# A change to a kernel

A Trainium2 kernel in raw Bass. Each change is traced through the code before it is run; then its result is given, and at the end why.

## The inputs

From the reference program:

~~~python
kernel_name = 'mk_decoder_preln_d2_seqx_r8_4beb38'
~~~

The reference program's inputs, by name, type and shape:

~~~text
x: float32 [4, 256, 256]
ctx_512: float32 [4, 1601, 64]
L0_attn_Wk: float32 [256, 256]
L0_attn_Wv: float32 [256, 256]
L0_attn_Wr: float32 [256, 256]
L0_attn_Wo: float32 [256, 256]
L0_attn_time_decay: float32 [16, 16]
L0_attn_time_first: float32 [16, 16]
L0_xattn_Wq: float32 [2048, 256]
L0_xattn_w_kc_q: float32 [16, 128, 192]
L0_xattn_w_kc_kv: float32 [16, 128, 64]
L0_xattn_W_qr: float32 [16, 192, 64]
L0_xattn_W_kr: float32 [16, 64, 64]
L0_xattn_Wo: float32 [256, 2048]
L0_ffn_gate_weight: float32 [8, 256]
L0_ffn_w1: float32 [8, 256, 256]
L0_ffn_w2: float32 [8, 256, 256]
L1_attn_w_qkv: float32 [3072, 256]
L1_attn_w_o: float32 [256, 2048]
L1_attn_qn_g: float32 [128]
L1_attn_qn_b: float32 [128]
L1_attn_kn_g: float32 [128]
L1_attn_kn_b: float32 [128]
L1_xattn_Wq: float32 [256, 256]
L1_xattn_Wkv_expand: float32 [512, 64]
L1_xattn_Wout: float32 [256, 256]
L1_ffn_router_w: float32 [16, 256]
L1_ffn_router_bias: float32 [16]
L1_ffn_Wu: float32 [16, 256, 128]
L1_ffn_Wg: float32 [16, 256, 128]
L1_ffn_Wd: float32 [16, 128, 256]
L1_ffn_Su: float32 [1, 256, 256]
L1_ffn_Sg: float32 [1, 256, 256]
L1_ffn_Sd: float32 [1, 256, 256]
~~~

## The kernel

This version passes the check below. Parts that the changes do not touch are left out, as marked.

~~~python
from contextlib import ExitStack
import numpy as np
import concourse.bass as bass
from concourse import mybir
P = 128
F32 = mybir.dt.float32
F32R = mybir.dt.float32r
BF16 = mybir.dt.bfloat16
U32 = mybir.dt.uint32
IndirectOffsetOnAxis = bass.IndirectOffsetOnAxis
ALU = mybir.AluOpType
ACT = mybir.ActivationFunctionType
AX = mybir.AxisListType.X
LN_EPS = 1e-5
B, T, C = 4, 256, 256
NT = B * T // P
KC = C // P
HALF = 512
L = 1601
LT = (L + P - 1) // P
LREST = L - (LT - 1) * P
D = 64
H = 16
PAIRS = H // 2
QW = 192
# ... lines 26 to 31 left out
TILES1 = (2 * B * T + E1 * (P - 1)) // P
# ... lines 33 to 60 left out
def decoder(nc, x, ctx_512, L0_attn_Wk, L0_attn_Wv, L0_attn_Wr, L0_attn_Wo, L0_attn_time_decay, L0_attn_time_first,
# ... lines 62 to 66 left out
    with ExitStack() as ctx:
        base = [nc.sbuf_base]
        def sb(name, shape, dt=F32):
            return ctx.enter_context(nc.sbuf_tensor(name, shape, dt))
        def sem(name):
            return ctx.enter_context(nc.semaphore(name))
        X = sb("X", [P, NT, C])
# ... lines 74 to 81 left out
        def at(name, offset, shape, dt=F32):
# ... lines 83 to 89 left out
        PS = ctx.enter_context(nc.psum_tensor("PS", [P, 8 * 512], F32))
        r_nat = at("r_nat", 112672, [P, 4, KC, C])
        r_wt = at("r_wt", 120864, [P, 4, KC, C])
        r_w = at("r_w", 0, [P, KC, B * T])
        r_wv = at("r_wv", 8192, [P, KC, B * T])
        r_sig = at("r_sig", 16384, [P, KC, B * T])
        r_num = at("r_num", 24576, [P, KC, B * T])
        r_den = at("r_den", 32768, [P, KC, B * T])
        r_decay = at("r_decay", 40960, [P, KC, B * T])
        r_ones = at("r_ones", 49152, [P, B * T])
# ... lines 100 to 102 left out
        KVR = at("KVR", 91168, [P, B, LT, D])
        U = at("U", 184576, [P, PAIRS, C])
        cosk = at("cosk", 192768, [P, LT, D])
        sink = at("sink", 196096, [P, LT, D])
        DUP = at("DUP", 192768, [P, LT, 2 * D])
        kt1 = at("kt1", 120864, [P, LT, D])
        kt2 = at("kt2", 124192, [P, LT, D])
# ... lines 110 to 116 left out
        W2E = at("W2E", 45056, [P, PAIRS, QW + 32])
# ... lines 118 to 120 left out
        W2 = at("W2", 104480, [P, PAIRS, 2, 256])
# ... lines 122 to 126 left out
        QALL = at("QALL", 0, [P, PAIRS, B, 2, T], F32R)
        z_w = [[at(f"z_w{p}{i}", 8192 * (p or PAIRS - 1) + 3072 * i, [P, KC, 3 * P], F32R) for i in range(2)] for p in range(PAIRS)]
        z_HTh, z_HTl = at("z_HTh", 176384, [P, 2, KC, HALF], F32R), at("z_HTl", 168192, [P, 2, KC, HALF], F32R)
        KH = [at("KH0", 65536, [P, L + 1], F32R), at("KH1", 78400, [P, L + 1], F32R)]
# ... lines 131 to 136 left out
        pm = [at(f"pm{i}", 143392 + 128 * i, [P, 2, 2, 4]) for i in range(2)]
        nm = [at(f"nm{i}", 143456 + 32 * i, [P, 4]) for i in range(2)]
        CTX = at("CTX", 151744, [P, PAIRS, B * T])
# ... lines 140 to 154 left out
        xs0 = nc.dram_tensor("slot_rows_3", [SLOTS0, C], F32, kind="Internal").ap()
        ys0 = nc.dram_tensor("slot_results_3", [SLOTS0, C], F32, kind="Internal").ap()
# ... lines 157 to 166 left out
        QKT = at("QKT", 0, [P, 20, B * T])
# ... lines 168 to 197 left out
        y_latT = at("y_latT", 138240, [D, B, T])
        y_hm = at("y_hm", 142336, [P, 2])
        y_kr = at("y_kr", 86016, [P, KC, B * T])
        y_km = [at("y_km0", 94208, [P, 2, B * T]), at("y_km1", 18432, [P, 2, B * T])]
        y_q = at("y_q", 143360, [P, KC, B * T])
        PAD = 32
        y_v = at("y_v", 184576, [P, B, 2, H, PAD])
        y_ax = [at("y_ax0", 176384, [P, 2, B * T]), at("y_ax1", 151552, [P, 2, B * T])]
# ... lines 206 to 240 left out
        e_hs = at("e_hs", 102400, [P, 2, B * T])
# ... lines 242 to 249 left out
        xs1 = nc.dram_tensor("token_rows_6", [B * T, C], F32, kind="Internal").ap()
        ys1 = nc.dram_tensor("tile_results_6", [TILES1 * P, C], F32, kind="Internal").ap()
# ... lines 252 to 255 left out
        banks = PsumBanks(PS, filled, emptied)
# ... lines 257 to 299 left out
        stored = sem("output_stored")
        phase_ended = sem("phase_ended")
        var_ready = sem("variances_ready")
        std_ready = sem("deviations_ready")
        hstd_ready = sem("head_deviations_ready")
        hn_ready = sem("normalised_tiles")
        dve_step = sem("dve_step")
        act_step = sem("act_step")
        pool_step = sem("pool_step")
        ones_set = sem("ones_set")
        guard_set = sem("variance_guard_set")
        w_exp = sem("rwkv_exp_ready")
        decay_exp = sem("decay_exp_ready")
        rw_ready = sem("rwkv_mixed")
        w2_cleared = sem("folded_weights_cleared")
        decay_set = sem("decays_ready")
        scan_step = sem("decayed_sums_ready")
        eps_added = sem("denominators_guarded")
        gated = sem("numerators_gated")
        q_high = sem("query_high_parts")
        dup_ready = sem("kv_duplicated")
        kt_full = sem("keys_turned")
        kh_ready = sem("key_high_parts")
        kl_ready = sem("key_low_parts")
        rows_set = sem("key_pads_set")
# ... lines 325 to 330 stand in the diff
        st_full = sem("turned_scores_filled")
        p_ready = sem("weights_exponentiated")
        ctx_part = sem("context_chunks_added")
        ctx_read = sem("context_moved_out")
        acc_step = sem("weights_added_by_pool")
        sum_full = sem("weight_sums_filled")
        norm_done = sem("context_normalised")
        mask_ready = sem("expert_choice_ready")
        e_shift = sem("logits_shifted")
        e_exp = sem("logits_exponentiated")
        comb_ready = sem("combine_ready")
        sq_ready = sem("squares_ready")
        m_part = sem("rotated_parts")
        m_sum = sem("rotated_summed")
        qk_ready = sem("rotated_ready")
        sh_ready = sem("scores_shifted")
        si_ready = sem("sums_inverted")
        sn_ready = sem("softmax_ready")
        mask_set = sem("causal_mask_ready")
        tables_ready = sem("head_rotation_tables_ready")
        m_scaled = sem("rotated_scaled")
# ... lines 352 to 390 stand in the diff
            return w[:, e, :] if len(w.shape) == 3 else w[:, e, :, :].rearrange("p k i -> p (k i)")
        A_UNITS = [(b, g, st) for b in range(B) for g in range(HKV) for st in range(2)]
        Y_UNITS = [(b, ct, hg, st) for ct in range(KC) for b in range(B) for hg in range(2) for st in range(2)]
        def heads_in_bank(tag, unit):
            return 2 if tag == "y" else 4 // (unit[-1] + 1)
        ctx.enter_context(nc.allow_non_contiguous_dma(reason="small strided loads"))
        block = ctx.enter_context(nc.Block())
        def ended(eng, n):
            eng.drain().then_inc(phase_ended, 1)
            eng.wait_ge(phase_ended, 4 * n)
        @block.tensor
        def _(pe):
            def begin(key, by):
                ps = banks.claim(key, by)
                if banks.earlier(key) is not None:
                    pe.wait_ge(*banks.emptied(banks.earlier(key)))
                return ps
            def mm(o, a, b, start=True, stop=True, **kw):
                return nc.tensor.matmul(o, a, b, start=start, stop=stop, **kw)
            def turn(key, by, parts):
                ps = begin(key, by)
                c = 0
                for a in parts:
                    r, w = a.shape
                    last = nc.tensor.transpose(ps[0:w, c:c + r], a, ident[0:r, 0:r])
# ... lines 416 to 427 left out
            def chan_product(k, key, by, w, half):
                ps = begin(key, by)
                for kc in range(KC):
                    last = mm(ps, w(kc), HT[k][:, kc, half * HALF:(half + 1) * HALF], kc == 0, kc == KC - 1)
                last.then_inc(filled, 1)
            def split_product(o, parts):
                for i, (ah, al, bh, bl) in enumerate(parts):
                    mm(o, ah, bh, i == 0, False)
                    mm(o, ah, bl, False, False)
                    last = mm(o, al, bh, False, i == len(parts) - 1)
                return last
            def out_product(key, pairs):
                ps = begin(key, "dve")
                for i, (a, b) in enumerate(pairs):
                    last = mm(ps[:, 0:C], a, b, i == 0, i == len(pairs) - 1)
# ... lines 443 to 460 left out
            for h in range(H):
                ps = begin(("w1", h), "act")
                for kc in range(KC):
                    last = mm(ps[:, kc * QW:(kc + 1) * QW], x_wq[:, h, kc * P:(kc + 1) * P], x_kcq[:, h, :])
# ... lines 465 to 473 left out
            for g in range(4):
                ps = begin(("w2t", g), "act")
                for i in range(2):
                    for s in range(2):
                        h = 4 * g + 2 * i + s
                        last = mm(ps[s * D:(s + 1) * D, i * QW:(i + 1) * QW], WkrT[:, h * D:(h + 1) * D], WqrT[:, h * QW:(h + 1) * QW])
# ... lines 480 to 482 left out
            for g in range(4):
                ps = begin(("u", g), "act")
                for i in range(2):
                    for s in range(2):
                        h = 4 * g + 2 * i + s
                        last = mm(ps[s * D:(s + 1) * D, i * C:(i + 1) * C], x_kckv[:, h, :], x_woT[:, h, :])
# ... lines 489 to 493 left out
            for p in range(PAIRS):
                ps = begin(("w2", p), "act")
                for c, (whole, rest) in enumerate(((0, P), (QW // 2, 32))):
                    o = 256 * c
                    nc.tensor.transpose(ps[:, o:o + P], W2E[:, p, whole:whole + P], ident[:, :])
                    for s in range(2):
                        rows = slice(s * D, (s + 1) * D)
                        last = mm(ps[rows, o + P + s * D:o + P + (s + 1) * D], W2E[rows, p, rest:rest + D], ident[rows, rows])
# ... lines 502 to 505 left out
                p, half = n // 2, n % 2
                pe.wait_ge(w1_split, p + 1)
                for j in range(3):
                    ps = begin(("z", p, half, j), "dve")
                    wh, wl = (w[:, :, j * P:(j + 1) * P] for w in z_w[p])
                    split_product(ps, [(wh[:, kc, :], wl[:, kc, :], z_HTh[:, half, kc, :], z_HTl[:, half, kc, :])
                                       for kc in range(KC)]).then_inc(filled, 1)
            def q_job(n):
                p, half, s = n // 2, n % 2, n % 2
                pe.wait_ge(*banks.emptied(("z", p, half, 2)))
                ps = begin(("q", p, half), "dve")
                for c, r in enumerate((zc, zs)):
                    mm(ps[0:64, :], W2[:, p, c, 0:64], r[:, s, 0, :], c == 0, False, skip_group_check=True)
                    mm(ps[64:128, :], W2[:, p, c, 64:128], r[:, s, 1, :], c == 0, False, skip_group_check=True)
                for c, r in enumerate((zc, zs)):
                    last = mm(ps, W2[:, p, c, 128:256], r[:, s, 2, :], False, c == 1, skip_group_check=True)
                last.then_inc(filled, 1)
            wait_ht(1)
            z_jobs(0)
            for n in range(2 * PAIRS):
                if n + 1 < 2 * PAIRS:
                    z_jobs(n + 1)
                q_job(n)
            ended(pe, 2)
            def st_begin(*item):
                n = ST_AT[item]
# ... lines 532 to 542 stand in the diff
                for i, lt in enumerate(range(4 * q, min(4 * q + 4, LT))):
                    w = P if lt < LT - 1 else LREST
# ... lines 545 to 567 stand in the diff
                nc.tensor.transpose(ps[0:4, 0:P], nm[u % 2][:, :], ident[:, :]).then_inc(mt_full, 1)
            def turned_scores(u, blocks):
                b, p = divmod(u, PAIRS)
                if blocks is FRONT:
                    pe.wait_ge(qh_moved[u % 2], 32 * (u // 2 + 1))
                    pe.wait_ge(qm_ready, u + 1)
                for lt in blocks:
                    w = P if lt < LT - 1 else LREST + 1
                    ps = st_begin("block", LT * u + lt)[0:w, :]
                    mm(ps, KH[b % 2][:, lt * P:lt * P + w], QALL[:, p, b, :, :], True, False)
                    mm(ps, KL[b % 2][0:68, lt * P:lt * P + w], QM[u % 2][0:68, :], False, True).then_inc(st_full, 1)
            def context(u, blocks):
                b = u // PAIRS
                if blocks is FRONT and u >= 1:
                    pe.wait_ge(ctx_read, u)
                for lt in blocks:
                    c, j = divmod(lt, 2)
                    w = P if lt < LT - 1 else LREST
                    pe.wait_ge(p_ready, LT * u + lt + 1)
                    for h in range(2):
                        last = mm(CTX_BANK[h * D:(h + 1) * D, 0:T], KVR[0:w, b, lt, :],
                                  PW[c][0:w, j * HALF + h * T:j * HALF + (h + 1) * T], lt == 0, lt == LT - 1)
                    if j == 1 or lt == LT - 1:
# ... lines 591 to 610 stand in the diff
                    context(u - 1, BACK)
                for n in middle:
                    plain_scores(n)
                turned_scores(u, BACK)
                for n in late:
                    plain_scores(n)
                if u + 1 < UNITS:
# ... lines 618 to 626 stand in the diff
            for t in range(NT):
                out_product(("xo", t), [(CTX[:, p, t * P:(t + 1) * P], U[:, p, :]) for p in range(PAIRS)])
            turn_x(2)
            ended(pe, 4)
            pe.wait_ge(moe0_loaded, 16 * 5)
            turn(("gT", 0), "act", [g_nat[:, 0:P]])
            turn(("gT", 1), "act", [g_nat[:, P:C]])
            pe.wait_ge(*banks.emptied(("gT", 1)))
            def logits0():
                ps = begin("logits0", "dve")
                for t in range(NT):
                    for kc in range(KC):
                        last = mm(ps[:, t * E0:(t + 1) * E0], HT[2][:, kc, t * P:(t + 1) * P], g_T[:, kc, :], kc == 0, kc == KC - 1)
                last.then_inc(filled, 1)
            def rank0():
                pe.wait_ge(mask_ready, NT - 1)
                ps = begin("rank0", "dve")
                mm(ps[:, 0:NT * E0], f_tri[:, :], f_oh[:, :, 0:E0], True, False)
                mm(ps[:, 0:NT * E0], ones[:, :], f_pre[:, :, 0:E0], False, True).then_inc(filled, 1)
            def slots_turned(g):
                pe.wait_ge(rows_back[g], 16)
                turn(("xg", g), "dve" if g % 2 else "act",
                     [f_xg[:, j, kc * P:(kc + 1) * P] for kc in range(KC) for j in (2 * g, 2 * g + 1)])
            def up0(e):
                pe.wait_ge(*banks.emptied(("xg", GROUP0[e])))
                if e >= 1:
                    pe.wait_ge(*banks.emptied(("xg", GROUP0[e] - 1))) if GROUP0[e] else None
                ps = begin(("u0", e), "act")
                for it in range(KC):
                    for kc in range(KC):
                        last = mm(ps[:, it * CAP0:(it + 1) * CAP0], f_w1[:, e, kc, it * P:(it + 1) * P],
                                  f_xT[:, kc, e * CAP0:(e + 1) * CAP0], kc == 0, kc == KC - 1)
                last.then_inc(filled, 1)
            def down0(e):
                pe.wait_ge(*banks.emptied(("u0", e)))
                ps = begin(("d0", e), "dve")
                for i in range(2):
                    for it in range(KC):
                        o = it * CAP0 + i * CAP0 // 2
                        last = mm(ps[0:CAP0 // 2, i * C:(i + 1) * C], f_hT[:, e % 2, o:o + CAP0 // 2], f_w2[:, e, it, :],
# ... lines 667 to 687 left out
            def qkv(n):
                t, g = n // 6, n % 6
                ps = begin(("qkv", t, g), "dve" if g < 5 else "act")
                for kc in range(KC):
                    last = mm(ps, HT[3][:, kc, t * P:(t + 1) * P], a_wT[:, kc, g * HALF:(g + 1) * HALF], kc == 0, kc == 1)
# ... lines 693 to 719 left out
            def mask(ps, st, heads):
                diagonal = ps[:, 0:heads * P * (st + 1)].rearrange("p (h k) -> p h k", h=heads)[:, :, st * P:(st + 1) * P]
                mm(diagonal, s_identb[:, :], s_maskb[:, :].unsqueeze(1).to_broadcast([P, heads, P]), True, False,
                   skip_group_check=True)
            def a_score(n, unit):
                b, g, st = unit
                tok = slice((2 * b + st) * P, (2 * b + st + 1) * P)
                nk = P * (st + 1)
                for i in range(st + 1):
                    ps = begin(("a", "s", n, i), "act")
                    heads = 4 // (st + 1)
                    mask(ps, st, heads)
                    for j in range(heads):
                        h = 4 * g + i * 2 + j
                        last = mm(ps[:, j * nk:(j + 1) * nk], QKT[:, h, tok], QKT[:, H + g, 2 * b * P:2 * b * P + nk], False,
                                  j == heads - 1, skip_group_check=True)
                    last.then_inc(filled, 1)
            def a_use(n, unit):
                b, g, st = unit
                ps = begin(("a", "o", n), "dve")
                for kb in range(st + 1):
                    last = mm(ps, a_v[:, 2 * b + kb, g * P:(g + 1) * P], s_pt[:, n % 2, kb, :], kb == 0, kb == st)
                last.then_inc(filled, 1)
            def latents():
# ... lines 744 to 748 left out
                for ct in range(KC):
                    for g in range(2):
                        pe.wait_ge(*banks.emptied(("ylat", g)))
                        ps = begin(("yk", ct, g), "act")
                        mm(ps, y_kvT[:, ct * P:(ct + 1) * P], y_latT[:, 2 * g:2 * g + 2, :]).then_inc(filled, 1)
                for b in range(B):
                    ps = begin(("yv", b), "act")
                    for kb in range(2):
                        last = mm(ps[:, kb * C:(kb + 1) * C], y_latT[:, b, kb * P:(kb + 1) * P], y_kvT[:, 2 * P:4 * P])
# ... lines 758 to 771 left out
            def y_score(n, unit):
                b, ct, hg, st = unit
                tok = slice((2 * b + st) * P, (2 * b + st + 1) * P)
                nk = P * (st + 1)
                pe.wait_ge(km_ready, 2 * (ct + 1))
                pe.wait_ge(*banks.emptied(("yq", ct, b // 2)))
                both = [begin(("y", "s", n, i), "act") for i in range(2)]
                for ps in both:
                    mask(ps, st, 2)
                for i, ps in enumerate(both):
                    rows = slice(32 * (2 * hg + i), 32 * (2 * hg + i + 1))
                    last = mm(ps[:, 0:2 * nk], y_q[rows, ct, tok], y_km[ct][rows, :, b * T:b * T + nk], False, True,
                              skip_group_check=True)
                last.then_inc(filled, 2)
            def y_use(n, unit):
                b, ct, hg, st = unit
                ps = begin(("y", "o", n), "dve")
                for kb in range(st + 1):
                    for i in range(4):
                        last = mm(ps[PAD * i:PAD * (i + 1), 0:P], y_v[:, b, kb, 8 * ct + 4 * hg + i, :],
                                  s_pt[:, n % 2, kb, i * P:(i + 1) * P], kb == 0, kb == st, skip_group_check=True)
# ... lines 793 to 808 left out
            def logits1(half):
# ... lines 810 to 812 left out
                for t in range(4 * half, 4 * half + 4):
                    for kc in range(KC):
                        last = mm(ps[:, t * E1:(t + 1) * E1], HT[5][:, kc, t * P:(t + 1) * P], m_rT[:, kc, :],
                                  kc == 0, kc == KC - 1)
                last.then_inc(filled, 1)
            def shared_up(i, n):
                half, it = divmod(n, 2)
                ps = begin((("su", "sg")[i], n), ("act", "dve_shared")[i])
                for kc in range(KC):
                    last = mm(ps, m_wug[:, E1 + it, kc, i * P:(i + 1) * P], HT[5][:, kc, half * HALF:(half + 1) * HALF],
                              kc == 0, kc == KC - 1)
                last.then_inc(filled, 1)
            def rank1():
                pe.wait_ge(choice_ready, 1)
                ps = begin("rank1", "dve")
                both = e_any[:, :, :].rearrange("p e t -> p (e t)")
                mm(ps[:, 0:P], e_trim, both)
                mm(ps[:, P:2 * P], ones[:, :], both).then_inc(filled, 1)
            def tile_tokens():
                ps = begin("ids", "dve")
                for n in range(2 * NT):
                    if n % NT == 0:
                        pe.wait_ge(onehot_ready, n // NT + 1)
                    last = mm(ps[:, 0:64], e_B[:, n, :], e_A[:, n, :, :].rearrange("p s j -> p (s j)"), n == 0, n == 2 * NT - 1)
# ... lines 837 to 840 left out
            def tile_up(j):
                pe.wait_ge(*banks.emptied(("ex", j)))
                ps = begin(("eu", j), "dve")
                for kc in range(KC):
                    last = mm(ps[:, 0:2 * P], e_xT[:, j % 2, kc, :], m_wug[:, bass.ds(of_tile[j], 1), kc, :],
# ... lines 846 to 850 left out
            def tile_down(j):
                pe.wait_ge(*banks.emptied(("eh", j)))
                ps = begin(("ey", j), "act")
                mm(ps[:, 0:C], e_hT[:, j % 2, :], m_wd[:, bass.ds(of_tile[j], 1), :]).then_inc(filled, 1)
# ... lines 855 to 886 left out
        @block.scalar
        def _(act):
            steps = [0]
            def link(ins):
                steps[0] += 1
                ins.then_inc(act_step, 1)
                act.wait_ge(act_step, steps[0])
            def copy_out(key, dst, src=None):
                ps = banks.take(key, "act")
                act.wait_ge(*banks.filled(key))
                nc.scalar.activation(dst, src(ps) if src else ps, ACT.Copy).then_inc(emptied["act"], 1)
# ... lines 898 to 953 left out
            for g in range(4):
                ps = banks.take(("w2t", g), "act")
                act.wait_ge(*banks.filled(("w2t", g)))
                src = ps[:, 0:2 * QW].rearrange("p (i q) -> p i q", i=2)
                nc.scalar.activation(W2E[:, 2 * g:2 * g + 2, 0:QW], src, ACT.Copy)
                nc.scalar.activation(W2E[:, 2 * g:2 * g + 2, QW:QW + 32], src[:, :, 0:32], ACT.Copy).then_inc(emptied["act"], 1)
            for g in range(4):
                copy_out(("u", g), U[:, 2 * g:2 * g + 2, :])
            def folded(pairs):
                for p in pairs:
                    ps = banks.take(("w2", p), "act")
                    act.wait_ge(*banks.filled(("w2", p)))
                    src = ps.rearrange("p (c w) -> p c w", c=2)
                    nc.scalar.activation(W2[:, p, :, 0:P], src[:, :, 0:P], ACT.Copy)
                    nc.scalar.activation(W2[0:D, p, :, P:P + D], src[0:D, :, P:P + D], ACT.Copy)
                    nc.scalar.activation(W2[D:P, p, :, P + D:256], src[D:P, :, P + D:256], ACT.Copy).then_inc(emptied["act"], 1)
# ... lines 970 to 973 left out
            folded(range(4, PAIRS))
# ... lines 975 to 979 left out
            for n in range(2 * PAIRS):
                p, half = n // 2, n % 2
                act.wait_ge(*banks.filled(("q", p, half)))
                for s in range(2):
                    rows = slice(s * D, (s + 1) * D)
                    src = banks.bank(("q", p, half))[rows, :].rearrange("p (b t) -> p b t", b=2)
                    nc.scalar.activation(QALL[rows, p, 2 * half:2 * half + 2, s, :], src, ACT.Copy).then_inc(q_high, 1)
            ended(act, 2)
            def keys(b, q):
                act.wait_ge(kt_full, 4 * b + q + 1)
                w = min(HALF, L - q * HALF)
                nc.scalar.activation(KH[b % 2][:, q * HALF:q * HALF + w], st_bank("keys", b, q)[:, 0:w], ACT.Copy).then_inc(kh_ready, 1)
            def weights(u, blocks):
                for lt in blocks:
                    c, j = divmod(lt, 2)
                    if u > 0 and j == 0:
                        act.wait_ge(ctx_part, CHUNKS * (u - 1) + c + 1)
                        act.wait_ge(acc_step, ADDS * (u - 1) + (max(c, 1) if c < 6 else ADDS))
                    rows = P if c < 6 else LREST
                    act.wait_ge(st_full, LT * u + lt + 1)
                    nc.scalar.activation(PW[c][0:rows, j * HALF:(j + 1) * HALF], st_bank("block", LT * u + lt)[0:rows, :],
                                         ACT.Exp).then_inc(p_ready, 1)
            def context_out(u):
                b, p = divmod(u, PAIRS)
                act.wait_ge(ctx_part, CHUNKS * (u + 1))
                nc.scalar.activation(CTX[:, p, b * T:(b + 1) * T], CTX_BANK[:, 0:T], ACT.Copy).then_inc(ctx_read, 1)
            for q in range(4):
                keys(0, q)
            for u in range(UNITS):
                weights(u, FRONT)
                if u >= 1:
                    context_out(u - 1)
                weights(u, BACK)
                if keys_due(u):
                    keys(*keys_due(u))
            context_out(UNITS - 1)
# ... lines 1016 to 1044 left out
            def scaled(n):
                act.wait_ge(hinv_ready, n + 1)
                act.wait_ge(m_sum, n + 1)
                for h in range(4):
                    m1 = a_m1[:, n % 6, h * P:(h + 1) * P]
                    ins = nc.scalar.activation(m1, m1, ACT.Copy, scale=a_ss[:, n % 4, h:h + 1])
                ins.then_inc(m_scaled, 1)
# ... lines 1052 to 1069 left out
            def softmax_units(tag, units, base_n, scale):
                for k in range(len(units) + 3):
# ... lines 1072 to 1079 left out
                    if k < len(units):
                        st = units[k][-1]
                        nk = P * (st + 1)
# ... lines 1083 to 1086 left out
                        for i in range(4 // per):
                            ps = banks.take((tag, "s", k, i), "act")
                            for j in range(per):
                                h = i * per + j
                                ins = nc.scalar.activation(s_sc[:, k % 4, h, 0:nk], ps[:, j * nk:(j + 1) * nk], ACT.Exp,
                                                           bias=s_nb[:, k % 3, h:h + 1], scale=scale,
                                                           accum_out=s_sm[:, k % 3, h:h + 1])
                                if j == per - 1:
                                    ins.then_inc(emptied["act"], 1)
# ... lines 1096 to 1147 left out
        @block.vector
        def _(dve):
            steps = [0]
            def link(ins):
                steps[0] += 1
                ins.then_inc(dve_step, 1)
                dve.wait_ge(dve_step, steps[0])
            V = nc.vector
            def copy_out(key, dst, src=None):
                ps = banks.take(key, "dve")
                dve.wait_ge(*banks.filled(key))
                V.tensor_copy(dst, src(ps) if src else ps).then_inc(emptied["dve"], 1)
            def normalise(k, g, before=None):
# ... lines 1161 to 1166 left out
                for t in tiles:
                    dve.wait_ge(dve_step, steps[0] - 3 + t - 4 * g)
                    ins = V.bn_aggr(mv[:, t, :], stats[:, t, :])
                ins.then_inc(var_ready, 1)
# ... lines 1171 to 1236 left out
                    if n >= 2:
                        dve.wait_ge(*banks.filled(("q", (n - 2) // 2, n % 2)))
                    V.tensor_tensor(zc[:, s, j, :], ps, cosq[:, j, :], ALU.mult)
                    V.tensor_tensor(zs[:, s, j, :], ps, sinq[:, j, :], ALU.mult).then_inc(emptied["dve"], 1)
            def lows(n):
                p, half, s = n // 2, n % 2, n % 2
                ps = banks.take(("q", p, half), "dve")
                dve.wait_ge(q_high, 2 * (n + 1))
                if n >= 2:
                    dve.wait_ge(q_moved[s], 32 * (n // 2))
                for i in range(2):
                    rows = slice(i * D, (i + 1) * D)
                    hi = QALL[rows, p, 2 * half:2 * half + 2, i, :].bitcast(F32)
                    ins = V.tensor_tensor(qlo[s][rows, :].rearrange("p (b t) -> p b t", b=2),
                                          ps[rows, :].rearrange("p (b t) -> p b t", b=2), hi, ALU.subtract)
                ins.then_inc(emptied["dve"], 1)
            rotate(0)
            for n in range(2 * PAIRS):
                if n + 1 < 2 * PAIRS:
                    rotate(n + 1)
                lows(n)
            ended(dve, 2)
            def keys(b, q):
                dve.wait_ge(kh_ready, 4 * b + q + 1)
                w = min(HALF, L - q * HALF)
                cols = slice(q * HALF, q * HALF + w)
# ... lines 1263 to 1285 stand in the diff
                    dve.wait_ge(st_full, LT * (u - 1))
                V.tensor_tensor(QM[u % 2][64:68, :].rearrange("p (j t) -> p j t", j=4),
                                st_bank("maxima", u)[0:4, 0:P].unsqueeze(1).to_broadcast([4, 4, P]),
                                ident[0:4, 0:4].unsqueeze(2).to_broadcast([4, 4, P]), ALU.mult).then_inc(qm_ready, 1)
# ... lines 1290 to 1317 stand in the diff
            ended(dve, 3)
            turned_norm(2, added("xo"))
            ended(dve, 4)
            def bcast(a, n):
                return a.unsqueeze(2).to_broadcast([P, a.shape[1], n])
            def first_choice(src, E, dst, m):
                link(V.tensor_reduce(f_mx[:, m, :], src, AX, ALU.max))
                link(V.tensor_tensor(f_v[:, :, 0:E], src, bcast(f_mx[:, m, :], E), ALU.is_equal))
                link(V.tensor_tensor(f_v[:, :, 0:E], f_v[:, :, 0:E], f_rev[:, :, 0:E], ALU.mult))
                link(V.tensor_reduce(f_mx[:, 3, :], f_v[:, :, 0:E], AX, ALU.max))
                link(V.tensor_tensor(dst, f_v[:, :, 0:E], bcast(f_mx[:, 3, :], E), ALU.is_equal))
            lg = f_l[:, :, 0:E0]
            dve.wait_ge(moe0_loaded, 16 * 5)
            copy_out("logits0", lg, lambda ps: ps[:, 0:NT * E0].rearrange("p (t e) -> p t e", t=NT))
            dve.wait_ge(*banks.emptied("logits0"))
            first_choice(lg, E0, f_oh[:, :, 0:E0], 0)
            V.tensor_tensor(f_b[:, :, 0:E0], lg, bcast(f_mx[:, 0, :], E0), ALU.subtract).then_inc(e_shift, 1)
            link(V.memset(f_pre[:, 0, :], 0.0))
            for t in range(1, NT):
                dve.wait_ge(mask_ready, t - 1) if t > 1 else None
                V.tensor_tensor(f_pre[:, t, 0:E0], f_pre[:, t - 1, 0:E0], f_oh[:, t - 1, 0:E0], ALU.add).then_inc(mask_ready, 1)
            dve.wait_ge(e_exp, 1)
            link(V.tensor_reduce(f_mx[:, 1, :], f_e[:, :, 0:E0], AX, ALU.add))
            link(V.reciprocal(f_mx[:, 2, :], f_mx[:, 1, :]))
            ps = banks.take("rank0", "dve")
            rank = ps[:, 0:NT * E0].rearrange("p (t e) -> p t e", t=NT)
# ... lines 1344 to 1350 left out
            link(V.tensor_reduce(f_slot[:, :], f_v[:, :, 0:E0], AX, ALU.add))
            V.tensor_copy(f_idx[:, :], f_slot[:, :]).then_inc(slots_ready, 1)
            def weigh(key, n, e):
# ... lines 1354 to 1357 left out
                for tt in range(2):
                    t = 4 * (n % 2) + 2 * key[2] + tt
                    ins = V.scalar_tensor_tensor(X[:, t, :], ps[:, tt * C:(tt + 1) * C], f_comb[:, t, e:e + 1], X[:, t, :],
                                                 ALU.mult, ALU.add)
                ins.then_inc(emptied["dve"], 1)
            def centre(kc):
                for g in range(5):
                    dve.wait_ge(*banks.emptied(("awT", kc, g)))
                for h in (0, 10):
                    qk = a_wT[:, kc, h * P:(h + 10) * P].rearrange("p (h d) -> p h d", d=P)
                    mu = a_mu[:, kc, h:h + 10]
                    link(V.tensor_reduce(mu, qk, AX, ALU.add))
# ... lines 1370 to 1398 left out
            def parts(n):
# ... lines 1400 to 1404 left out
                src, m1, m2 = ps.rearrange("p (h d) -> p h d", h=4), m1_of(n), a_m2[:, n % 2, :].rearrange("p (h d) -> p h d", h=4)
# ... lines 1406 to 1409 left out
                V.tensor_tensor(m1, src, table(a_gc[:, i, s, :]), ALU.mult)
                V.tensor_tensor(m2[:, :, 0:64], src[:, :, 64:128], table(a_gs[:, i, s, 0:64]), ALU.mult)
                V.tensor_tensor(m2[:, :, 64:128], src[:, :, 0:64], table(a_gs[:, i, s, 64:128]), ALU.mult).then_inc(m_part, 1)
                V.tensor_reduce(a_ss[:, n % 4, :], a_sq[:, n % 2, :].rearrange("p (h d) -> p h d", h=4), AX,
# ... lines 1414 to 1425 left out
            def softmax_units(tag, units, base_n, scale, after):
                for k in range(len(units) + 4):
                    if k < len(units):
                        per, nk = heads_in_bank(tag, units[k]), P * (units[k][-1] + 1)
                        for i in range(4 // per):
                            key = (tag, "s", k, i)
                            dve.wait_ge(*banks.filled(key))
                            ins = V.tensor_reduce(s_mx[:, k % 3, i * per:(i + 1) * per],
                                                  banks.bank(key)[:, 0:per * nk].rearrange("p (h k) -> p h k", h=per), AX, ALU.max)
                        link(ins)
# ... lines 1436 to 1447 left out
            def a_after(n, unit):
                b, g, st = unit
                copy_out(("a", "o", n), QKT[:, 4 * g:4 * g + 4, (2 * b + st) * P:(2 * b + st + 1) * P])
# ... lines 1451 to 1453 left out
            def y_after(n, unit):
                b, ct, hg, st = unit
                copy_out(("y", "o", n), y_ax[ct][:, hg, (2 * b + st) * P:(2 * b + st + 1) * P], lambda ps: ps[:, 0:P])
# ... lines 1457 to 1461 left out
            def hidden(n):
                half, it = divmod(n, 2)
# ... lines 1464 to 1470 left out
            for half in range(2):
                dve.wait_ge(*banks.filled(("logits1", half)))
                ins = V.tensor_tensor(half_of(f_b, half), logits[half], m_rb[:, :].unsqueeze(1).to_broadcast([P, 4, E1]), ALU.add)
            link(ins)
# ... lines 1475 to 1478 left out
            for half in range(2):
                ins = V.tensor_reduce(half_of(f_mx[:, 0, :], half), logits[half], AX, ALU.max)
            link(ins)
# ... lines 1482 to 1492 left out
            link(V.tensor_reduce(e_nt[:, :], e_cmp[:, :, :], AX, ALU.add))
# ... lines 1494 to 1499 left out
            link(V.tensor_reduce(e_slot[:, :, :], e_sel[:, :, :, :], AX, ALU.add))
# ... lines 1501 to 1513 left out
            link(V.tensor_reduce(e_ef[:, :], e_past[:, :, :], AX, ALU.add))
# ... lines 1515 to 1517 left out
            V.tensor_reduce(e_idf[:, :], ps[:, 0:64].rearrange("p (s j) -> p j s", s=2), AX, ALU.add).then_inc(emptied["dve"], 1)
# ... lines 1519 to 1543 left out
            link(V.tensor_reduce(e_s[:, :, :], e_sel[:, :, :, :], AX, ALU.add))
# ... lines 1545 to 1554 left out
        @block.gpsimd
        def _(pool):
            G = nc.gpsimd
            steps = [0]
            def link(ins):
                steps[0] += 1
                ins.then_inc(pool_step, 1)
# ... lines 1562 to 1565 left out
            G.memset(KVR[:, :, LT - 1, :], 0.0).then_inc(kv_cleared, 1)
# ... lines 1567 to 1579 left out
            def split(p):
                wide, narrow = slice(0, 2 * P), slice(2 * P, 3 * P)
                src = W1[:, :, 3 * P * p:3 * P * (p + 1)].rearrange("p k (h q) -> p k h q", h=2)
                high, low = ([w[:, :, cols].rearrange("p k (h q) -> p k h q", h=2) for cols in (wide, narrow)] for w in z_w[p])
                parts = (src[:, :, :, 0:P], src[:, :, :, P:QW])
                for i in range(2):
                    link(G.tensor_copy(high[i], parts[i]))
                for i in range(2):
                    ins = G.tensor_tensor(low[i], parts[i], high[i].bitcast(F32), ALU.subtract)
                ins.then_inc(w1_split, 1)
# ... lines 1590 to 1602 left out
            for p in range(1, PAIRS):
                if p == PAIRS - 1:
# ... lines 1605 to 1610 left out
            for k in (*KH, *KL):
# ... lines 1612 to 1615 left out
            def added_up(u):
                for i in range(5):
                    pool.wait_ge(p_ready, LT * u + 2 * i + 4)
# ... lines 1619 to 1628 left out
                pool.wait_ge(p_ready, LT * (u + 1))
                G.tensor_tensor(WS[u % 2][0:LREST, :], WS[u % 2][0:LREST, :], PW[6][0:LREST, :], ALU.add).then_inc(acc_step, 1)
            for u in range(UNITS):
                b, p = divmod(u, PAIRS)
                n = (u + 1) // PAIRS + 1 if u else 1
                if (u == 0 or p == PAIRS - 1) and n < B:
# ... lines 1635 to 1684 left out
            def over_sums(n, unit, base_n):
                nk = P * (unit[-1] + 1)
                pool.wait_ge(si_ready, base_n + n + 1)
                for h in range(4):
                    ins = G.tensor_scalar(s_sc[:, n % 4, h, 0:nk], s_sc[:, n % 4, h, 0:nk], s_ri[:, n % 4, h:h + 1], 1.0,
                                          ALU.mult, ALU.mult)
                ins.then_inc(sn_ready, 1)
# ... lines 1692 to 1697 left out
            for n, unit in enumerate(A_UNITS):
# ... lines 1699 to 1703 left out
            for n, unit in enumerate(Y_UNITS):
# ... lines 1705 to 1720 left out
        @block.sync
        def _(sp):
# ... lines 1723 to 1751 left out
            for b in range(B):
                whole = (LT - 1) * P
                sp.dma_start(KVR[:, b, 0:LT - 1, :], ctx_512[b, 0:whole, :].rearrange("(t p) d -> p t d", p=P)).then_inc(kv_loaded, 16)
                sp.dma_start(KVR[0:LREST, b, LT - 1, :], ctx_512[b, whole:L, :]).then_inc(kv_loaded, 16)
            for n in range(2 * PAIRS):
                p, half, s = n // 2, n % 2, n % 2
                sp.wait_ge(*banks.emptied(("q", p, half)))
                for i in range(2):
                    o = slice((1 - i) * D, (2 - i) * D)
                    sp.dma_start(QALL[o, p, 2 * half:2 * half + 2, i, :].bitcast(F32),
                                 qlo[s][i * D:(i + 1) * D, :].bitcast(F32).rearrange("p (b t) -> p b t", b=2)).then_inc(q_moved[s], 16)
            for s in range(2):
                sp.wait_ge(q_moved[s], 32 * PAIRS)
            sp.wait_ge(phase_ended, 4 * 2)
            for u in range(UNITS):
                b, p = divmod(u, PAIRS)
                if u >= 2:
                    sp.wait_ge(st_full, LT * (u - 1))
                for h in range(2):
                    sp.dma_start(QM[u % 2][0:D, h * T:(h + 1) * T].bitcast(F32),
                                 QALL[h * D:(h + 1) * D, p, b, h, :].bitcast(F32)).then_inc(qh_moved[u % 2], 16)
# ... lines 1773 to 1783 left out
            for i, a in enumerate((L1_attn_qn_g, L1_attn_qn_b, L1_attn_kn_g, L1_attn_kn_b)):
# ... lines 1785 to 1801 left out
            for b in range(B):
                sp.dma_start(y_lat[:, 2 * b:2 * b + 2, :], ctx_512[b, 0:T, :].rearrange("(t p) d -> p t d", p=P)).then_inc(lat_loaded, 16)
# ... lines 1804 to 1809 left out
            def up_weights(a, z):
                for i, w in enumerate((L1_ffn_Wu, L1_ffn_Wg)):
# ... lines 1812 to 1820 left out
            for i, w in enumerate((L1_ffn_Su, L1_ffn_Sg)):
# ... lines 1822 to 1835 left out
def shape_constants():
# ... lines 1837 to 1841 left out
    a = np.repeat(angles(T, QW, 10000.0), 2, axis=-1)
# ... lines 1843 to 1845 left out
    pair = lambda t: np.tile(np.concatenate([t.T[i] for i in (slice(0, P), slice(0, P), slice(P, QW), slice(P, QW))])
                             .reshape(3, P, T).transpose(1, 0, 2), (1, 1, 2))
    c["cosq_c"], c["sinq_c"] = pair(cos), pair(other)
    a = np.zeros((LT * P, D), f)
    a[:L] = np.repeat(angles(L, D, 10000.0), 2, axis=-1)
    sign = np.concatenate([-np.ones(D // 2, f), np.ones(D // 2, f)])
    rows = lambda t: t.reshape(LT, P, D).transpose(1, 0, 2)
# ... lines 1853 to 1855 left out
    row = lambda a: np.broadcast_to(np.asarray(a, f), (P, len(a)))
# ... lines 1857 to 1860 left out
    a = angles(T, P, 1000000.0)
# ... lines 1862 to 1875 left out
def kernel(**inputs):
# ... lines 1877 to 1883 left out
    for name in _INS + _CONSTS:
        a = _np.ascontiguousarray(inputs[name] if name in inputs else consts[name])
        arrays[f"in_{name}_dram"] = a
        args.append(nc.dram_tensor(f"in_{name}_dram", a.shape, _mybir.dt.from_np(a.dtype), kind="ExternalInput").ap())
    for i, (shape, dtype) in enumerate(_OUTS):
        dt = _mybir.dt.from_np(_np.dtype(dtype))
        args.append(nc.dram_tensor(f"out_{i}_dram", shape, dt, kind="ExternalOutput").ap())
# ... lines 1891 to 1894 left out
~~~

## The check

Each version is built for the chip and then run in the instruction-level simulator with its race detector on. The run must end, and the outputs must be finite and agree with the reference within bounds. A version can fail by a data race, a semaphore race, a deadlock, NaN or inf, wrong values, a read of memory that it has not written, or a refusal by the build. The simulator fills memory that was never written with NaN and refuses most reads of bytes that still belong to an earlier tile.

## Change 1, to the kernel above

~~~diff
--- before.py
+++ after.py
@@ -325,6 +325,8 @@
         qh_moved = [sem(f"query_high_rows_moved_{i}") for i in range(2)]
         nat_full = sem("plain_scores_filled")
         nat_read = sem("plain_scores_reduced")
+        tail_full = sem("plain_tails_filled")
+        tail_read = sem("plain_tails_reduced")
         mx_ready = sem("query_maxima_ready")
         mt_full = sem("query_maxima_turned")
         qm_ready = sem("maximum_rows_ready")
@@ -352,39 +354,37 @@
         hinv_ready = sem("head_deviations_inverted")
         UNITS = B * PAIRS
         CHUNKS = 7
+        PLAINS = 6
         ADDS = 7
         FRONT, BACK = range(0, 6), range(6, LT)
         CTX_BANK = PS[:, 7 * 512:8 * 512]
         def keys_due(u):
             b, p = divmod(u, PAIRS)
             return (b + 1, p // 2) if p % 2 == 0 and b < B - 1 else None
+        AHEAD = 2
         def plains_after(u):
-            return [[n for n in range(CHUNKS * (u + 1) + a, CHUNKS * (u + 1) + z) if n < CHUNKS * UNITS]
-                    for a, z in ((2, 4), (4, 6), (6, 9))]
-        ST_ITEMS = [("keys", 0, q) for q in range(4)] + [("maxima", 0)]
-        PL_ITEMS = [("plain", n) for n in range(CHUNKS + 2)]
+            return [[n for n in range(PLAINS * (u + 1) + a, PLAINS * (u + 1) + z) if n < PLAINS * UNITS]
+                    for a, z in ((2, 4), (4, 6), (6, 8))]
+        ST_ITEMS = [("keys", 0, q) for q in range(4)] + [("tail", 0), ("maxima", 0)]
         for u in range(UNITS):
-            ST_ITEMS += [("block", LT * u + lt) for lt in range(LT)]
+            ST_ITEMS += [("block", LT * u + lt) for lt in FRONT]
+            ST_ITEMS += [("tail", u + 1)] if u + 1 < UNITS else []
+            ST_ITEMS += [("block", LT * u + lt) for lt in BACK]
             ST_ITEMS += [("maxima", u + 1)] if u + 1 < UNITS else []
             ST_ITEMS += [("keys", *keys_due(u))] if keys_due(u) else []
-            PL_ITEMS += [("plain", n) for group in plains_after(u) for n in group]
-            PL_ITEMS += [("sums", u - 1)] if u else []
-        PL_ITEMS += [("sums", UNITS - 1)]
+            ST_ITEMS += [("sums", u - 1)] if u else []
+        ST_ITEMS += [("sums", UNITS - 1)]
         ST_AT = {item: n for n, item in enumerate(ST_ITEMS)}
-        PL_AT = {item: n for n, item in enumerate(PL_ITEMS)}
         def st_bank(*item):
             n = ST_AT[item] % 3
             return PS[:, n * 512:(n + 1) * 512]
-        def plain_banks(*item):
-            n = 3 + 2 * (PL_AT[item] % 2)
-            return PS[:, n * 512:(n + 2) * 512]
+        def plain_banks(n):
+            return PS[:, (3 + 2 * (n % 2)) * 512:(5 + 2 * (n % 2)) * 512]
         def st_freed(n):
             kind, *at_ = ST_ITEMS[n]
             return {"keys": lambda: (kl_ready, 4 * at_[0] + at_[1] + 1), "maxima": lambda: (qm_ready, at_[0] + 1),
-                    "block": lambda: (p_ready, at_[0] + 1)}[kind]()
-        def plain_freed(n):
-            kind, i = PL_ITEMS[n]
-            return (nat_read, i + 1) if kind == "plain" else (norm_done, i + 1)
+                    "block": lambda: (p_ready, at_[0] + 1), "tail": lambda: (tail_read, at_[0] + 1),
+                    "sums": lambda: (norm_done, at_[0] + 1)}[kind]()
         GROUP0 = [((e + 1) * CAP0 - 1) // (2 * P) for e in range(E0)]
         NEXT0 = [range(GROUP0[e] + 1 if e else 0, GROUP0[min(e + 1, E0 - 1)] + 1) for e in range(E0)]
         def expert(w, e):
@@ -532,11 +532,6 @@
                 if n >= 3:
                     pe.wait_ge(*st_freed(n - 3))
                 return st_bank(*item)
-            def plain_begin(*item):
-                n = PL_AT[item]
-                if n >= 2:
-                    pe.wait_ge(*plain_freed(n - 2))
-                return plain_banks(*item)
             def keys(b, q):
                 pe.wait_ge(dup_ready, 2 * (b + 1))
                 ps = st_begin("keys", b, q)
@@ -545,23 +540,31 @@
                     last = nc.tensor.transpose(ps[:, i * P:i * P + w], DUP[0:w, lt, :], ident[0:w, 0:w])
                 last.then_inc(kt_full, 1)
             def plain_scores(n):
-                u, i = divmod(n, CHUNKS)
+                u, i = divmod(n, PLAINS)
                 b, p = divmod(u, PAIRS)
                 if n == 0:
                     pe.wait_ge(rows_set, 1)
                     for s in range(2):
                         pe.wait_ge(q_moved[s], 32 * PAIRS)
-                both = plain_begin("plain", n)
+                if n >= 2:
+                    pe.wait_ge(nat_read, n - 1)
                 if p == 0:
-                    pe.wait_ge(kl_ready, 4 * b + (4 if i == 6 else i % 3 + 1))
+                    pe.wait_ge(kl_ready, 4 * b + i % 3 + 1)
                 for h in range(2):
-                    ps = both[:, h * 512:(h + 1) * 512]
-                    for st in range(2) if i == 6 else (i // 3,):
-                        a, z = (0, HALF) if i < 6 else (st * P, st * P + 66)
-                        k0 = 3 * HALF if i == 6 else i % 3 * HALF
-                        last = mm(ps[:, a:z], QALL[h * D:(h + 1) * D, p, b, h, st * P:(st + 1) * P],
-                                  KH[b % 2][h * D:(h + 1) * D, k0:k0 + z - a])
+                    st, k0 = i // 3, i % 3 * HALF
+                    last = mm(plain_banks(n)[:, h * 512:(h + 1) * 512], QALL[h * D:(h + 1) * D, p, b, h, st * P:(st + 1) * P],
+                              KH[b % 2][h * D:(h + 1) * D, k0:k0 + HALF])
                 last.then_inc(nat_full, 1)
+            def plain_tail(u):
+                b, p = divmod(u, PAIRS)
+                ps = st_begin("tail", u)
+                if p == 0:
+                    pe.wait_ge(kl_ready, 4 * b + 4)
+                for h in range(2):
+                    for st in range(2):
+                        a = h * 256 + st * P
+                        last = mm(ps[:, a:a + 66], QALL[:, p, b, h, st * P:(st + 1) * P], KH[b % 2][:, 3 * HALF:3 * HALF + 66])
+                last.then_inc(tail_full, 1)
             def turn_maxima(u):
                 pe.wait_ge(mx_ready, u + 1)
                 ps = st_begin("maxima", u)
@@ -591,20 +594,23 @@
                         last.then_inc(ctx_part, 1)
             def weight_sums(u):
                 pe.wait_ge(acc_step, ADDS * (u + 1))
-                ps = plain_begin("sums", u)
+                ps = st_begin("sums", u)
                 for h in range(2):
                     last = mm(ps[h * D:(h + 1) * D, 0:T], ones[:, 0:D], WS[u % 2][:, h * T:(h + 1) * T])
                 last.then_inc(sum_full, 1)
             for q in range(4):
                 keys(0, q)
-            for n in range(CHUNKS):
+            for n in range(PLAINS):
                 plain_scores(n)
+            plain_tail(0)
             turn_maxima(0)
-            for n in range(CHUNKS, CHUNKS + 2):
+            for n in range(PLAINS, PLAINS + AHEAD):
                 plain_scores(n)
             for u in range(UNITS):
                 early, middle, late = plains_after(u)
                 turned_scores(u, FRONT)
+                if u + 1 < UNITS:
+                    plain_tail(u + 1)
                 for n in early:
                     plain_scores(n)
                 if u >= 1:
@@ -618,9 +624,9 @@
                     turn_maxima(u + 1)
                 if keys_due(u):
                     keys(*keys_due(u))
-                context(u, FRONT)
                 if u >= 1:
                     weight_sums(u - 1)
+                context(u, FRONT)
             context(UNITS - 1, BACK)
             weight_sums(UNITS - 1)
             ended(pe, 3)
@@ -1263,23 +1269,25 @@
                 V.tensor_tensor(KL[b % 2][0:D, cols], st_bank("keys", b, q)[0:D, 0:w], KH[b % 2][0:D, cols].bitcast(F32),
                                 ALU.subtract).then_inc(kl_ready, 1)
             def maxima(n):
-                u, i = divmod(n, CHUNKS)
+                u, i = divmod(n, PLAINS)
                 dve.wait_ge(nat_full, n + 1)
                 if i == 0 and u >= 2:
                     dve.wait_ge(mx_ready, u - 1)
-                src = plain_banks("plain", n).rearrange("p (h c) -> p h c", h=2)
-                if i < 6:
-                    ins = V.tensor_reduce(pm[u % 2][:, :, i // 3, i % 3], src, AX, ALU.max)
-                else:
-                    src = src[:, :, 0:2 * P].rearrange("p h (s c) -> p h s c", s=2)[:, :, :, 0:LREST]
-                    ins = V.tensor_reduce(pm[u % 2][:, :, :, 3], src, AX, ALU.max)
-                ins.then_inc(nat_read, 1)
-                if i == 6:
-                    dve.wait_ge(nat_read, n + 1)
-                    if u >= 2:
-                        dve.wait_ge(mt_full, u - 1)
-                    V.tensor_reduce(nm[u % 2][:, :].rearrange("p (h s) -> p h s", h=2), pm[u % 2][:, :, :, :], AX, ALU.max,
-                                    negate=True).then_inc(mx_ready, 1)
+                src = plain_banks(n).rearrange("p (h c) -> p h c", h=2)
+                V.tensor_reduce(pm[u % 2][:, :, i // 3, i % 3], src, AX, ALU.max).then_inc(nat_read, 1)
+            def tail_maxima(u):
+                dve.wait_ge(tail_full, u + 1)
+                if u >= 2:
+                    dve.wait_ge(mx_ready, u - 1)
+                src = st_bank("tail", u).rearrange("p (h s c) -> p h s c", h=2, s=2)[:, :, :, 0:LREST]
+                V.tensor_reduce(pm[u % 2][:, :, :, 3], src, AX, ALU.max).then_inc(tail_read, 1)
+            def all_maxima(u):
+                dve.wait_ge(nat_read, PLAINS * (u + 1))
+                dve.wait_ge(tail_read, u + 1)
+                if u >= 2:
+                    dve.wait_ge(mt_full, u - 1)
+                V.tensor_reduce(nm[u % 2][:, :].rearrange("p (h s) -> p h s", h=2), pm[u % 2][:, :, :, :], AX, ALU.max,
+                                negate=True).then_inc(mx_ready, 1)
             def maximum_rows(u):
                 dve.wait_ge(mt_full, u + 1)
                 if u >= 2:
@@ -1290,28 +1298,34 @@
             def normalised(u):
                 b, p = divmod(u, PAIRS)
                 dve.wait_ge(sum_full, u + 1)
-                sums = plain_banks("sums", u)[:, 0:T]
+                sums = st_bank("sums", u)[:, 0:T]
                 link(V.reciprocal(sums, sums))
                 dve.wait_ge(ctx_read, u + 1)
                 out_ = CTX[:, p, b * T:(b + 1) * T]
                 V.tensor_tensor(out_, out_, sums, ALU.mult).then_inc(norm_done, 1)
             for q in range(4):
                 keys(0, q)
-            for n in range(CHUNKS):
+            for n in range(PLAINS):
                 maxima(n)
+            tail_maxima(0)
+            all_maxima(0)
             maximum_rows(0)
-            for n in range(CHUNKS, CHUNKS + 2):
+            for n in range(PLAINS, PLAINS + AHEAD):
                 maxima(n)
             for u in range(UNITS):
                 early, middle, late = plains_after(u)
-                for n in (*early, *middle, *late[0:2]):
+                if u + 1 < UNITS:
+                    tail_maxima(u + 1)
+                for n in (*early, *middle):
+                    maxima(n)
+                if u + 1 < UNITS:
+                    all_maxima(u + 1)
+                for n in late:
                     maxima(n)
                 if u + 1 < UNITS:
                     maximum_rows(u + 1)
                 if keys_due(u):
                     keys(*keys_due(u))
-                for n in late[2:]:
-                    maxima(n)
                 if u >= 1:
                     normalised(u - 1)
             normalised(UNITS - 1)
~~~

### Trace

1. The hunks, in order.
 - Semaphores: `tail_full` and `tail_read` are added.
 - Tables: `PLAINS = 6`, `AHEAD = 2`. `PL_ITEMS` and its two helpers go. `ST_ITEMS` gains "tail" and "sums". Plain banks become banks 3-4 or 5-6 by `n % 2`.
 - PE: `plain_begin` goes. `plain_scores` loses its seventh chunk, and `plain_tail` takes that work in an st bank.
 - PE: `weight_sums` moves to an st bank and before `context(u, FRONT)`.
 - DVE: `maxima` is split into `maxima`, `tail_maxima` and `all_maxima`. `normalised` reads an st bank. The loop order changes.

2. Does the PE issue order match `ST_ITEMS`? At the start PE runs keys 0..3, plains 0..5, `plain_tail(0)`, `turn_maxima(0)`, which gives items 0..5 on banks 0,1,2,0,1,2. In trip u the order is FRONT blocks, `plain_tail(u + 1)`, BACK blocks, `turn_maxima(u+1)`, keys, `weight_sums(u-1)`. The table appends in that same order, and "sums", UNITS - 1 is last on both. `context` uses only bank 7. The orders agree, so item n-3 is always the previous holder of the bank.

3. Is each bank freed by its true last reader?
 - Tail 0 (item 4, bank 1) waits for keys 1 with `kl_ready` 2. The DVE subtraction there comes after `kh_ready`, so the ACT read is finished too.
 - Maxima 0 waits for `kl_ready` 3, and block 0 for `kl_ready` 4.
 - Block 1 follows tail 0 with `tail_read` 1, and block 2 follows maxima 0 with `qm_ready` 1.
 - In a middle trip, tail(u+1) follows block 3 (`p_ready` 13u+4), b6 follows b4, b7 follows b5, and b8 follows the tail (`tail_read` u+2).
 - Sums(u-1) follows b12 when keys are due and b11 otherwise. Block 2 of u+1 follows sums(u-1) with `norm_done` u.
 The `norm_done` increment sits on the last DVE instruction that reads the sums, after the linked in-place reciprocal, so nothing is still touching the bank. At the end sums 31 follows b11 of unit 31, and sums 30 sits in another bank.

4. Plain banks: `nat_read` must be n-1 before plain n. Plain n-2 leaves `nat_read` at n-1, so the count is exact. Sums no longer use these banks, so the parity of `n` alone is valid. The two heads (row tiles 0-63 and 64-127) go to separate banks, which the Trainium skill's PSUM page requires of different row tiles writing at the same time.

5. Plain indices. Before the loop n = 0..7. Trip 0 runs 8,9 early, 10,11 middle and 12,13 late. Trip 1 runs 14,15, then 16,17, then 18,19. In trip 30 early and middle give 188..191, and late (192,193) is filtered by 6*32 = 192. Trip 31 has none. Every index appears once and DVE walks the same lists. Unit u+1 is complete after middle, so `all_maxima(u + 1)` with `nat_read` 6(u+2) is met by DVE's own earlier instructions.

6. The new matmul: `QALL[:, p, b, h, st * P:(st + 1) * P]` against `KH[b % 2][:, 3 * HALF:3 * HALF + 66]`. The contraction was 64 rows and is now 128. Does this double the score? The sync block DMAs `qlo` into rows `(1 - i) * D` of slot i, so the other half holds the low part of the query. `KH` is the copy of the turned `DUP`, and the old plain scores already took keys at rows D..2D for head 1. The result is qhi·khi + qlo·khi, the form `turned_scores` itself uses in its first matmul. The maximum serves as the softmax shift, so a refinement at rounding size does no harm.

7. Are those bytes written before the read? Plain 0 waits `q_moved[s]` at 32 * PAIRS for both s and `rows_set` 1, and the same PE queue reaches `plain_tail` later. Columns 1536..1601 are 65 keys plus the pad column, and 3*512+66 = 1602 = L+1, in bounds. Both operands are F32R and both start at partition 0. The four outputs start at columns 0,128,256,384 of one bank. Each is a lone start matmul, so a later clear of written bits costs no data. The K=128 tile also gives no row-tile collision.

8. Key readiness for a tail of a new batch: `kl_ready` 4b+4 is needed at unit 8. Tail 8 is issued in trip 7, and keys(1,3) is due at u=6 on PE, ACT and DVE, so the wait can be met. Late plains 48,49 in trip 6 need `kl_ready` 5 and 6, from trips 0 and 2. DVE now runs all of late before `keys`, which is safe because late only asks for q 0 and 1. Plain i=2 of unit 8 falls in trip 7's early list, where q=2 is done.

9. `pm` and `nm` reuse. `tail_maxima(u)` waits `mx_ready` u-1, which is `all_maxima(u-2)`, the last reader of that `pm` slot. Late plain i=0 of unit u+2 waits `mx_ready` u+1, already issued in an earlier trip. `all_maxima` waits `nat_read` and `tail_read`, which covers the same-engine write-then-read that the Vector page says the drain does not cover. It also waits `mt_full` u-1 before rewriting `nm`. The tail view `(h s c)` with c=128 cut to 65 matches a = h*256 + st*128, and `pm[..., 3]` is [P,2,2]. Columns 0..3 of both st rows are all written.

10. Deadlock, trip u. PE stalls at b8 until `tail_read` u+2. DVE reaches `tail_maxima(u+1)` first in its trip, after `normalised(u-2)`, whose sums PE issued in trip u-1. DVE then waits early and middle plains, both issued on PE before b6. PE's late plains need `nat_read` 6u+11 and 6u+12, which are middle reads before `all_maxima`. `turn_maxima(u+1)` then finds `mx_ready`, since `all_maxima` precedes late on DVE.
 - ACT's BACK weights need `ctx_part` from `context(u-1, BACK)`, which PE issued before its BACK blocks.
 - `weight_sums(u-1)` waits `acc_step` 7u, fed by `p_ready` 13u, and b11 or b12 of unit u, none of which needs `context(u, FRONT)`.
 - `normalised(u-1)` needs `sum_full` u, and `ctx_read` u after `context(u-1, BACK)`.
 - Block 2 of u+1 then has `norm_done` u.
 No cycle appears.

11. `weight_sums` ahead of `context(u, FRONT)`: WS[(u-1)%2] is now read sooner, which only relaxes the pool. The pool's own waits on WS are in lines left out. `ctx_read` is still required before bank 7 is restarted.

12. Key buffer reuse: `keys(b+1, q)` on PE still follows every tail and block of batch b-1 in order, and ACT writes KH after `kt_full`. The tail of unit 8b-1 ran in trip 8b-2, so it closes well before.

13. Leftovers: `CHUNKS` remains for `ctx_part`. No printed line still names `PL_AT`, `plain_begin` or `plain_freed`. Two extra semaphores count against the 256 on the core, of which some are reserved, and the printed lists give no sign of the limit, though the total cannot be formed.

14. Weighing: no fault was found. The riskiest new access is the in-place reciprocal of sums in an st bank that turned blocks soon reuse. It is closed by `"sums": lambda: (norm_done, at_[0] + 1)` together with the matching issue order of step 2. The forecast is a pass, with what remains of doubt on hidden lines.

Verdict before the run: it passes the check (chance of passing: 88 in 100).

### Result

The version passed the check. It also gave the right result on a Trainium2 chip.

## Why change 1 passed

A near version failed with a data race:

~~~text
PsumBankConflict: PSUM bank conflict (core 0): PE WRITE(PS) and the earlier PE WRITE(PS) both use PSUM bank 1, partitions 0-31, and nothing orders them: the earlier instruction is PE instruction #674 and engine PE is only synchronized with PE instructions through #669. PSUM collision: two Tensor Engine matmuls from different row tiles (stationary operands at SBUF partitions 0 and 64, tiling mode 64x128) write the same PSUM bank quadrant (partitions 0-127 and 0-127) without ordering. The PE array runs different row tiles of one tiling mode concurrently; on trn2 this is NRT error 1004 (PSUM_COLLISION) at 4 or more fp32 columns per matmul and silently wrong sums at 1-2 columns.
[cut]
~~~

From that version to this one (the hunks that bear on the fault; 5 others are left out):

~~~diff
--- before.py
+++ after.py
@@ -561,9 +561,8 @@
                 if p == 0:
                     pe.wait_ge(kl_ready, 4 * b + 4)
-                for st in range(2):
-                    for h in range(2):
+                for h in range(2):
+                    for st in range(2):
                         a = h * 256 + st * P
-                        last = mm(ps[:, a:a + 66], QALL[h * D:(h + 1) * D, p, b, h, st * P:(st + 1) * P],
-                                  KH[b % 2][h * D:(h + 1) * D, 3 * HALF:3 * HALF + 66])
+                        last = mm(ps[:, a:a + 66], QALL[:, p, b, h, st * P:(st + 1) * P], KH[b % 2][:, 3 * HALF:3 * HALF + 66])
                 last.then_inc(tail_full, 1)
             def turn_maxima(u):
~~~

The place most likely to break is `plain_tail`: it puts both heads' scores in one PSUM bank. This version contracts over all 128 partitions, `QALL[:, p, b, h, st * P:(st + 1) * P]` against `KH[b % 2][:, 3 * HALF:3 * HALF + 66]`, so its four matmuls use no separate row tiles.

The near version sliced both operands with `h * D:(h + 1) * D`. Its heads were then row tiles at SBUF partitions 0 and 64, alternating between h = 0 and h = 1. The message names those partitions, tiling mode 64x128 and bank 1. In this version's table tail 0 is item 4, and 4 % 3 = 1; if the near version's table, which is not printed, places it alike, the pair is likely two matmuls of `plain_tail(0)`; the message gives an id but no source line.

The deciding rule is in the message and on the Trainium skill's PSUM page: different row tiles of one tiling mode may not write one bank quadrant at the same time, and software must order them. `plain_scores` keeps 64-row slices but sends each head to its own bank through `h * 512:(h + 1) * 512`.

The full contraction stays correct because the opposite half of each `QALL` slot holds the low query part, moved from `qlo`, and the plain scores already read keys in both halves of `KH`.

The near diff has five other hunks that are not printed; the message reports only the row-tile conflict.

The trace in hindsight. Step 7 decided it: "The K=128 tile also gives no row-tile collision", with step 4 covering the plain banks and step 6 the meaning of the longer contraction.

One false detail, in step 3: sums(u-1) follows "b11 otherwise". In trip 31 no maxima or keys item follows b12, so sums 30 has b10 three items earlier. The table's wait covers this, and the finding is unaffected.

Step 14 names the in-place reciprocal as the riskiest access; the near run instead points to the tail matmul that step 7 closed. Step 11 leaves the pool's waits on `WS` to left-out lines, and step 13 leaves the semaphore total open. The result settles both for this build and run.

To carry over. When matmuls on different operand partition halves are moved into one shared PSUM bank, check whether they become different row tiles there. A contraction over all 128 partitions avoids that, provided the other half's data belongs in the sum.
